# A change to a kernel

A Trainium2 kernel in Tile for eight cores. Each change is traced through the code before it is run; then its result is given, and at the end why.

## The inputs

From the reference program:

~~~python
kernel_name = 'mk_seq_postln_d2_jaxref_r4_0cb0ba'
~~~

The reference program's inputs, by name, type and shape, before any split over the cores:

~~~text
L0_attn_x: bfloat16 [8, 512, 256]
L0_attn_Wqkv: bfloat16 [256, 768]
L0_attn_bqkv: bfloat16 [768]
L0_attn_Wout: bfloat16 [256, 256]
L0_attn_bout: bfloat16 [256]
L0_ffn_base_W: bfloat16 [256, 256]
L0_ffn_base_b: bfloat16 [256]
L0_ffn_shared_A: bfloat16 [16, 256]
L0_ffn_shared_B: bfloat16 [256, 16]
L0_ffn_routed_A: bfloat16 [6, 16, 256]
L0_ffn_routed_B: bfloat16 [6, 256, 16]
L0_ffn_router_W: bfloat16 [6, 256]
L0_ffn_router_b: bfloat16 [6]
L1_attn_w_qkv: bfloat16 [256, 768]
L1_attn_w_proj: bfloat16 [256, 256]
L1_attn_b_proj: bfloat16 [256]
L1_ffn_router_w: bfloat16 [256, 8]
L1_ffn_router_b: bfloat16 [8]
L1_ffn_sw1: bfloat16 [256, 512]
L1_ffn_sb1: bfloat16 [512]
L1_ffn_sw2: bfloat16 [512, 256]
L1_ffn_sb2: bfloat16 [256]
L1_ffn_rw1: bfloat16 [8, 256, 512]
L1_ffn_rb1: bfloat16 [8, 512]
L1_ffn_rw2: bfloat16 [8, 512, 256]
L1_ffn_rb2: bfloat16 [8, 256]
~~~

## The kernel

This version passes the check below. Lines that stand in the diff are not repeated here, as marked.

~~~python
import contextlib
import numpy as np
import ml_dtypes
import concourse.bass as bass
from concourse import mybir
BF = mybir.dt.bfloat16
F32 = mybir.dt.float32
U32 = mybir.dt.uint32
ACT = mybir.ActivationFunctionType
ALU = mybir.AluOpType
AX = mybir.AxisListType
PSUM = bass.MemoryType.PSUM
bf16 = ml_dtypes.bfloat16
def input_shard_spec():
    return {"L0_attn_x": (("core_a", "core_b", "hbm"), None, None)}
def _split3(v):
    v = np.asarray(v, np.float64)
    a = v.astype(bf16).astype(np.float64)
    b = (v - a).astype(bf16).astype(np.float64)
    c = (v - a - b).astype(bf16).astype(np.float64)
    return a, b, c
def _consts():
    start = 2.0 ** (-(2.0 ** -1))
    slopes = np.asarray([start ** i for i in range(16)], np.float32).astype(np.float64)
    pos = np.arange(512)
    mv = np.stack([pos % 128, pos // 128 * 128, np.ones(512), np.ones(512)])
    st = np.zeros((4, 2, 4, 4, 32))
    for g in range(4):
        for h in range(4):
            a = _split3(4.0 * slopes[4 * g + h])
            for r in range(3):
                st[0, 0, g, h, 16 + r] = 1.0
                st[1, 0, g, h, 19 + r] = 1.0
                st[2, 0, g, h, 22 + r] = a[r]
                st[2, 0, g, h, 25 + r] = a[r]
                st[2, 1, g, h, 16 + r] = -a[r]
                st[2, 1, g, h, 19 + r] = -a[r]
                st[0, 1, g, h, 22 + r] = 1.0
                st[1, 1, g, h, 25 + r] = 1.0
    i = np.arange(128)
    ed = np.exp(-slopes[None, :, None] * np.abs(i[:, None, None] - i[None, None, :]))
# ... lines 42 to 51 stand in the diff
    return mv, st, ed, one, sgn
def kernel(tc, ins, outs):
    nc = tc.nc
    out = outs[0]
    V, S, G, T, D = nc.vector, nc.scalar, nc.gpsimd, nc.tensor, nc.sync
    mv_n, st_n, ed_n, one_n, sg_n = _consts()
    tmv = nc.inline_tensor(mv_n.astype(bf16), name="c_mv")
    tst = nc.inline_tensor(st_n.astype(bf16), name="c_st")
    ted = nc.inline_tensor(ed_n.astype(bf16), name="c_ed")
    ton = nc.inline_tensor(one_n.astype(bf16), name="c_on")
    misc = np.zeros((128, 16), np.float32)
    misc[:, 0:8] = np.arange(8)[None]
    misc[:, 8:9] = sg_n
# ... lines 65 to 71 stand in the diff
        ps = stk.enter_context(tc.tile_pool(name="ps", bufs=2, space=PSUM))
        xin = ins["L0_attn_x"].rearrange("b (t p) d -> p (b t) d", p=128)
        xs = cp.tile([128, 4, 256], BF, name="xs")
        D.dma_start(out=xs[:], in_=xin)
# ... lines 76 to 85 stand in the diff
        D.dma_start(out=cst[0:3, :, :, :, 0:16], in_=tst[0:3, :, :, :, 0:16])
        D.dma_start(out=cst[3:4, :, :, :, 0:16],
                    in_=ins["L0_attn_bqkv"][0:512].rearrange("(o a g h r) -> o a g h r", o=1, a=2, g=4, h=4))
        cmv = cp.tile([4, 512], BF, name="cmv")
        S.dma_start(out=cmv[:], in_=tmv[:, :])
        ms = cp.tile([128, 16], F32, name="ms")
        S.dma_start(out=ms[:], in_=tms[:, :])
        iota8, sgn, mhalf, epst = ms[:, 0:8], ms[:, 8:9], ms[:, 9:10], ms[:, 10:11]
        bv = cp.tile([128, 256], BF, name="bv")
        D.dma_start(out=bv[:], in_=ins["L0_attn_bqkv"][512:768].partition_broadcast(128))
# ... lines 96 to 107 stand in the diff
        G.memset(ra[:], 0.0)
        D.dma_start(out=ra[0:6, :], in_=ins["L0_ffn_router_W"][:, :])
        D.dma_start(out=ra[8:24, :], in_=ins["L0_ffn_shared_A"][:, :])
        D.dma_start(out=ra[24:120, :], in_=ins["L0_ffn_routed_A"].rearrange("e r d -> (e r) d"))
        rb = cp.tile([128, 2, 7, 16], BF, name="rb")
        D.dma_start(out=rb[:, :, 0, :], in_=ins["L0_ffn_shared_B"].rearrange("(k p) r -> p k r", p=128))
        for k in range(2):
            D.dma_start(out=rb[:, k, 1:7, :],
# ... lines 116 to 127 stand in the diff
        D.dma_start(out=wpj[:], in_=ins["L1_attn_w_proj"].rearrange("(k p) n -> p k n", p=128))
        bp = cp.tile([128, 256], BF, name="bp")
        D.dma_start(out=bp[:], in_=ins["L1_attn_b_proj"][:].partition_broadcast(128))
        rtw = cp.tile([128, 2, 8], BF, name="rtw")
        D.dma_start(out=rtw[:], in_=ins["L1_ffn_router_w"].rearrange("(k p) n -> p k n", p=128))
        r1 = cp.tile([36, 128], BF, name="r1")
        D.dma_start(out=r1[0:32, :], in_=ins["L1_ffn_rb1"].rearrange("e (h p) -> (e h) p", p=128))
        D.dma_start(out=r1[32:36, :], in_=ins["L1_ffn_sb1"].rearrange("(h p) -> h p", p=128))
        r2 = cp.tile([9, 256], BF, name="r2")
        D.dma_start(out=r2[0:8, :], in_=ins["L1_ffn_rb2"][:, :])
        D.dma_start(out=r2[8:9, :], in_=ins["L1_ffn_sb2"][None, :])
        ew1 = cp.tile([128, 9, 2, 512], BF, name="ew1")
        ew2 = cp.tile([128, 9, 4, 256], BF, name="ew2")
        for e in range(9):
            a = ins["L1_ffn_rw1"][e] if e < 8 else ins["L1_ffn_sw1"]
            b = ins["L1_ffn_rw2"][e] if e < 8 else ins["L1_ffn_sw2"]
            D.dma_start(out=ew1[:, e], in_=a.rearrange("(k p) n -> p k n", p=128))
            D.dma_start(out=ew2[:, e], in_=b.rearrange("(k p) n -> p k n", p=128))
        wqp = cp.tile([128, 2, 2, 4, 4, 32], BF, name="wqp")
        V.memset(wqp[:].rearrange("p a k g h r -> p (a k g h r)").bitcast(U32), 0)
# ... lines 148 to 154 stand in the diff
            t = mt(tag)[:].bitcast(BF)
            o = 0
            m = srcs[0].shape[1]
            for s_ in srcs:
                kk = s_.shape[0]
                T.transpose(t[0:m, o:o + kk], s_, ident[0:kk, 0:kk])
                o += kk
            i_ = t[0:m, 0:o]
            if len(dst.shape) == 3:
                i_ = i_.rearrange("p (a b) -> p a b", a=dst.shape[1])
            ecopy(eng, out=dst, in_=i_)
        xT = cp.tile([128, 2, 512], BF, name="xT")
        for k in range(2):
            tp(xT[:, k, :], [xs[:, t, 128 * k:128 * k + 128] for t in range(4)], (V, S)[k], ("o", "m")[k])
        for a in (1, 0):
            for k in range(2):
                ecopy((V, G)[a], out=wqp[:, a, k, :, :, 0:16],
                      in_=wqkv[:, k, 256 * a:256 * a + 256].rearrange("p (g h r) -> p g h r", g=4, h=4))
        qa = [cp.tile([128, 512], BF, name=f"qa{g}") for g in range(4)]
        km = [cp.tile([128, 512], BF, name=f"km{g}") for g in range(4)]
        kp = [cp.tile([128, 512], BF, name=f"kp{g}") for g in range(4)]
        def qkproj(g, first=False):
            for a, dst in ((1, km[g]), (0, qa[g])):
                p_ = mt("o" if first else "m")
                for k in range(2):
                    T.matmul(p_[:], lhsT=wqp[:, a, k, g].rearrange("p h r -> p (h r)"), rhs=xT[:, k, :],
                             start=(k == 0), stop=False)
                T.matmul(p_[:], lhsT=cst[:, a, g].rearrange("p h r -> p (h r)"), rhs=cmv[:], start=False, stop=True)
                ecopy(S if (first and a == 0) else V, out=dst[:], in_=p_[:])
                if a:
                    (V if first else G).tensor_scalar(out=kp[g][:], in0=dst[:], scalar1=sgn, scalar2=None, op0=ALU.mult)
        def vproj(J):
            p_ = mt("m")
            for k in range(2):
                T.matmul(p_[:, 0:256], lhsT=xT[:, k, 128 * J:128 * J + 128], rhs=wqkv[:, k, 512:768],
                         start=(k == 0), stop=(k == 1))
            V.tensor_tensor(out=vaug[:, J, :, 0:16], in0=p_[:, 0:256].rearrange("p (h r) -> p h r", r=16),
                            in1=bv[:].rearrange("p (h r) -> p h r", r=16), op=ALU.add)
        w0 = cp.tile([128, 2, 256], BF, name="w0")
        ra_t = cp.tile([128, 2, 120], BF, name="ra_t")
        rb_t = cp.tile([112, 256], BF, name="rb_t")
        b1t = cp.tile([128, 36], F32, name="b1t")
        def prep_late():
            for k in range(2):
                tp(w0[:, k, :], [bw[:, o, 128 * k:128 * k + 128] for o in range(2)], V)
# ... lines 200 to 265 stand in the diff
            ix = wp.tile([128, 8], U32, tag="ix", name="ix")
            xf = wp.tile([128, 2], F32, tag="xf", name="xf")
            mk = wp.tile([128, 8], F32, tag="mk", name="mk")
            e_ = wp.tile([128, 8], F32, tag="e_", name="e_")
            em = wp.tile([128, 8], F32, tag="em", name="em")
            s_ = wp.tile([128, 2], F32, tag="ssum", name="ssum")
            V.max(out=m8[:], in_=lg)
            V.tensor_scalar(out=nm[:], in0=m8[:, 0:1], scalar1=-1.0, scalar2=None, op0=ALU.mult)
            S.activation(out=e_[:], in_=lg, func=ACT.Exp, bias=nm[:], accum_out=s_[:, 0:1])
            V.max_index(out=ix[:], in_max=m8[:], in_values=lg)
            V.tensor_copy(out=xf[:], in_=ix[:, 0:2])
            V.tensor_scalar(out=mk[:], in0=iota8, scalar1=xf[:, 0:1], scalar2=None, op0=ALU.is_equal)
            V.scalar_tensor_tensor(out=mk[:], in0=iota8, scalar=xf[:, 1:2], in1=mk[:], op0=ALU.is_equal, op1=ALU.add)
# ... lines 279 to 306 stand in the diff
            G.memset(w7[:, 0:1], 1.0)
            V.scalar_tensor_tensor(out=rv[:], in0=s_[:, 0:1], scalar=1e-6, in1=s_[:, 1:2], op0=ALU.mult, op1=ALU.add)
            V.reciprocal(out=rv[:], in_=rv[:])
            V.tensor_scalar(out=w7[:, 1:7], in0=em[:, 0:6], scalar1=rv[:], scalar2=None, op0=ALU.mult)
# ... lines 311 to 393 stand in the diff
            G.tensor_copy(out=wtb[t][:, 0:8], in_=wts[t][:, 0:8])
# ... lines 395 to 413 stand in the diff
                y_ = mt("o")
                for i, t in enumerate(ts):
                    for b in range(4):
                        T.matmul(y_[:, 256 * i:256 * i + 256], lhsT=h_[:, b, 128 * i:128 * i + 128], rhs=ew2[:, e, b, :],
                                 start=(b == 0), stop=(b == 3 and e < 8))
                    if e == 8:
                        T.matmul(y_[:, 256 * i:256 * i + 256], lhsT=wT[t][:], rhs=r2[:], start=False, stop=True)
                for i, t in enumerate(ts):
                    yi = y_[:, 256 * i:256 * i + 256]
                    if e < 8:
                        V.scalar_tensor_tensor(out=acc[t][:], in0=yi, scalar=wts[t][:, e:e + 1],
                                               in1=(x3 if e == 0 else acc)[t][:], op0=ALU.mult, op1=ALU.add)
                    else:
                        V.tensor_tensor(out=acc[t][:], in0=yi, in1=acc[t][:], op=ALU.add)
            first(0)
            for e in range(9):
                if e < 8:
                    first(e + 1)
                if e == 0 and hook:
                    hook()
                second(e)
                if e == 4:
# ... lines 436 to 482 stand in the diff
~~~

## The check

Each version is built for the chip and then run in the instruction-level simulator with its race detector on. The run must end, and the outputs must be finite and agree with the reference within bounds. A version can fail by a data race, a semaphore race, a deadlock, NaN or inf, wrong values, a read of memory that it has not written, or a refusal by the build. The simulator fills memory that was never written with NaN and refuses most reads of bytes that still belong to an earlier tile. Tile gives a tile its slot at its first write; tiles of one tag take their slots in the order in which the code first writes them, while other ready work may be reordered; a deadlock over slots is found when the kernel is built. The race detector takes semaphore waits and drains, with what follows from them, as order. Queue order serves between TensorE's matmuls and transposes, except in the row-tile case below; on another engine it does not order a compute instruction's write after an earlier compute instruction's read, whatever the distance. It also counts as data races, when nothing orders them, two engines on one PSUM bank and 32-partition quadrant, reads included; two matmuls from different row tiles of one tiling mode into one bank and quadrant; and two Pool instructions in which different Q7 cores both read or both write the same 16 partitions, the cores being counted from each operand's start partition. A wait on an engine's compute instruction covers its earlier compute instructions. Most reads of SBUF or PSUM bytes last written under another tensor's name are refused, padding included.

## Change 1, to the kernel above

~~~diff
--- before.py
+++ after.py
@@ -42,10 +42,7 @@
     ident = np.eye(128)
     bd = np.kron(np.eye(8), np.ones((16, 16)))
     bdc = np.kron(np.eye(8), np.ones((16, 1)))
-    dsel = np.zeros((128, 4, 32))
-    for g in range(4):
-        dsel[:, g, g::4] = 1.0
-    one = np.concatenate([ident, bd, bdc, dsel.reshape(128, 128)], 1)
+    one = np.concatenate([ident, bd, bdc], 1)
     sgn = np.ones((128, 1))
     for h in range(4):
         sgn[32 * h + 16:32 * h + 32] = -1.0
@@ -65,7 +62,6 @@
     misc[:, 9] = -0.5
     misc[:, 10] = 1e-5
     tms = nc.inline_tensor(misc, name="c_ms")
-    padr = nc.inline_tensor(np.full((1, 2), -1e30).astype(bf16), name="c_pad")
     with contextlib.ExitStack() as stk:
         cp = stk.enter_context(tc.tile_pool(name="cp", bufs=1))
         wp = stk.enter_context(tc.tile_pool(name="wp", bufs=3))
@@ -76,10 +72,9 @@
         wqkv = cp.tile([128, 2, 768], BF, name="wqkv")
         wv_ = ins["L0_attn_Wqkv"].rearrange("(k p) n -> p k n", p=128)
         S.dma_start(out=wqkv[:, :, 0:512], in_=wv_[:, :, 0:512])
-        on = cp.tile([128, 392], BF, name="on")
+        on = cp.tile([128, 264], BF, name="on")
         D.dma_start(out=on[:], in_=ton[:, :])
         ident, bdm, bdc = on[:, 0:128], on[:, 128:256], on[:, 256:264]
-        dsel = on[:, 264:392].rearrange("p (g c) -> p g c", g=4)
         S.dma_start(out=wqkv[:, :, 512:768], in_=wv_[:, :, 512:768])
         cst = cp.tile([4, 2, 4, 4, 32], BF, name="cst")
         D.dma_start(out=cst[:, :, :, :, 16:32], in_=tst[:, :, :, :, 16:32])
@@ -96,12 +91,10 @@
         ed = cp.tile([128, 16, 128], BF, name="ed")
         for g in range(4):
             D.dma_start(out=ed[:, 4 * g:4 * g + 4, :], in_=ted[:, 4 * g:4 * g + 4, :])
-        wo = cp.tile([128, 4, 256], BF, name="wo")
-        G.memset(wo[:], 0.0)
-        wov = ins["L0_attn_Wout"].rearrange("(g h r) d -> h r g d", g=4, h=4)
-        for h in range(4):
-            D.dma_start(out=wo[32 * h:32 * h + 16, :, :], in_=wov[h])
-        D.dma_start(out=wo[16:17, 0, :], in_=ins["L0_attn_bout"][None, :])
+        wo = cp.tile([128, 2, 256], BF, name="wo")
+        D.dma_start(out=wo[:], in_=ins["L0_attn_Wout"].rearrange("(k p) n -> p k n", p=128))
+        bo = cp.tile([128, 256], BF, name="bo")
+        D.dma_start(out=bo[:], in_=ins["L0_attn_bout"][:].partition_broadcast(128))
         bw = cp.tile([128, 2, 256], BF, name="bw")
         D.dma_start(out=bw[:], in_=ins["L0_ffn_base_W"].rearrange("(k p) n -> p k n", p=128))
         ra = cp.tile([128, 256], BF, name="ra")
@@ -116,12 +109,10 @@
                         in_=ins["L0_ffn_routed_B"][:, 128 * k:128 * k + 128, :].rearrange("e p r -> p e r"))
         bb = cp.tile([128, 256], BF, name="bb")
         D.dma_start(out=bb[:], in_=ins["L0_ffn_base_b"][:].partition_broadcast(128))
-        rbi = cp.tile([1, 16], BF, name="rbi")
-        D.dma_start(out=rbi[:, 0:6], in_=ins["L0_ffn_router_b"][None, :])
-        D.dma_start(out=rbi[:, 6:8], in_=padr[:, :])
-        D.dma_start(out=rbi[:, 8:16], in_=ins["L1_ffn_router_b"][None, :])
-        onr = cp.tile([1, 128], BF, name="onr")
-        G.memset(onr[:], 1.0)
+        rbi = cp.tile([128, 16], BF, name="rbi")
+        G.memset(rbi[:], -1e30)
+        D.dma_start(out=rbi[:, 0:6], in_=ins["L0_ffn_router_b"][:].partition_broadcast(128))
+        D.dma_start(out=rbi[:, 8:16], in_=ins["L1_ffn_router_b"][:].partition_broadcast(128))
         w1 = cp.tile([128, 2, 768], BF, name="w1")
         D.dma_start(out=w1[:], in_=ins["L1_attn_w_qkv"].rearrange("(k p) n -> p k n", p=128))
         wpj = cp.tile([128, 2, 256], BF, name="wpj")
@@ -148,7 +139,7 @@
         vaug = cp.tile([128, 4, 16, 32], BF, name="vaug")
         G.memset(vaug[:], 1.0)
         def mt(tag="m"):
-            return ps.tile([128, 512], F32, tag=tag, name="mt_" + tag, bufs={"m": 1, "o": 2, "d": 1}.get(tag, 2))
+            return ps.tile([128, 512], F32, tag=tag, name="mt_" + tag, bufs=2)
         def ecopy(eng, **kw):
             (eng.copy if eng is S else eng.tensor_copy)(**kw)
         def tp(dst, srcs, eng, tag="m"):
@@ -200,66 +191,76 @@
                 tp(ra_t[:, k, :], [ra[0:120, 128 * k:128 * k + 128]], V)
             tp(rb_t[:], [rb[:, k].rearrange("p e r -> p (e r)") for k in range(2)], V)
             tp(b1t[:], [r1[0:36, :]], V)
-        att = cp.tile([128, 4, 512], BF, name="att")
-        units = [(qq, g, pp) for qq in range(4) for g in range(4) for pp in range(2)]
+        attok = [cp.tile([128, 16, 16], BF, name=f"attok{t}") for t in range(4)]
+        dens = cp.tile([128, 4, 16], F32, name="dens")
+        units = [(qq, g, jp) for q0 in (0, 2) for g in range(4) for qq in (q0, q0 + 1) for jp in range(2)]
         ptiles, otiles = {}, {}
         def emit_s(u):
-            qq, g, pp = u
-            s_ = ps.tile([128, 2, 4, 128], F32, tag="s", name="s", bufs=2)
+            qq, g, jp = u
+            s_ = ps.tile([128, 2, 2, 2, 128], F32, tag="s", name="s", bufs=2)
             qs = slice(128 * qq, 128 * qq + 128)
-            for J in range(4):
+            for jj in range(2):
+                J = 2 * jp + jj
                 ks = slice(128 * J, 128 * J + 128)
-                for hh in range(2):
-                    r = 32 * (2 * pp + hh)
-                    n = 16 if J == qq else 32
-                    kk = km if J <= qq else kp
-                    T.matmul(s_[:, hh, J, :], lhsT=kk[g][r:r + n, ks], rhs=qa[g][r:r + n, qs], start=True, stop=True)
-            p_ = wp.tile([128, 2, 4, 128], BF, tag="p", name="p", bufs=4)
+                n = 16 if J == qq else 32
+                kk = km if J <= qq else kp
+                for h in (0, 2, 1, 3):
+                    T.matmul(s_[:, h // 2, jj, h % 2, :], lhsT=kk[g][32 * h:32 * h + n, ks],
+                             rhs=qa[g][32 * h:32 * h + n, qs], start=True, stop=True)
+            p_ = wp.tile([128, 2, 2, 2, 128], BF, tag="p", name="p", bufs=5)
             S.activation(out=p_[:], in_=s_[:], func=ACT.Exp, scale=0.25)
-            h0 = 4 * g + 2 * pp
-            eng = G if u != units[-1] else V
-            eng.tensor_tensor(out=p_[:, :, qq, :], in0=p_[:, :, qq, :], in1=ed[:, h0:h0 + 2, :], op=ALU.mult)
+            if qq // 2 == jp:
+                eng = G if u not in units[-4:] else V
+                pd = p_[:, :, qq % 2, :, :]
+                eng.tensor_tensor(out=pd, in0=pd,
+                                  in1=ed[:, 4 * g:4 * g + 4, :].rearrange("p (a b) q -> p a b q", a=2), op=ALU.mult)
             ptiles[u] = p_
         def emit_pv(u):
-            qq, g, pp = u
+            qq, g, jp = u
             if qq not in otiles:
-                otiles[qq] = (mt("o"), mt("d"))
-            o_, d_ = otiles[qq]
+                otiles[qq] = mt("o")
+            o_ = otiles[qq]
             p_ = ptiles.pop(u)
-            Js = [J for J in range(4) if J != qq] + [qq]
-            for n, J in enumerate(Js):
-                for hh in range(2):
-                    h = 2 * pp + hh
+            for jj in ((1, 0) if (qq // 2 == jp and qq % 2 == 0) else (0, 1)):
+                J = 2 * jp + jj
+                for h in range(4):
+                    if jp == 0:
+                        st = jj == (1 if (qq == 0) else 0)
+                        sp = False
+                    else:
+                        st = False
+                        sp = jj == (0 if (qq == 2) else 1)
                     T.matmul(o_[32 * h:32 * h + 32, 128 * g:128 * g + 128], lhsT=vaug[:, J, 4 * g + h, :],
-                             rhs=p_[:, hh, J, :], start=(n == 0), stop=(n == 3), tile_position=(0, 32 * h))
-            for n, J in enumerate(Js):
-                for hh in range(2):
-                    h = 2 * pp + hh
-                    T.matmul(d_[32 * h:32 * h + 32, 0:128], lhsT=dsel[:, g, :],
-                             rhs=p_[:, hh, J, :], start=(g == 0 and n == 0), stop=(g == 3 and n == 3),
-                             tile_position=(0, 32 * h))
-        def norm(qq):
-            o_, d_ = otiles.pop(qq)
-            rc = wp.tile([128, 128], F32, tag="rc", name="rc")
-            rbc = wp.tile([128, 4, 128], F32, tag="rbc", name="rbc")
-            V.reciprocal(out=rc[:], in_=d_[:, 0:128])
-            for g in range(4):
-                V.stream_shuffle(out=rbc[:, g, :], in_=rc[:], mask=[g] * 32)
-            V.tensor_tensor(out=att[:, :, 128 * qq:128 * qq + 128], in0=o_[:].rearrange("p (g q) -> p g q", g=4),
-                            in1=rbc[:], op=ALU.mult)
-        def layernorm(r_, dst, fast):
+                             rhs=p_[:, h // 2, jj, h % 2, :], start=st, stop=sp, tile_position=(0, 32 * h))
+        def norm(qq, gp, fast):
+            o_ = otiles[qq]
+            oe = wp.tile([128, 256], BF, tag="oe", name="oe")
+            ecopy(S if fast else V, out=oe[:], in_=o_[:, 256 * gp:256 * gp + 256])
+            t_ = mt("m")[:].bitcast(BF)
+            for i in range(2):
+                T.transpose(t_[:, 128 * i:128 * i + 128], oe[:, 128 * i:128 * i + 128], ident)
+            tv = t_[:, 0:256].rearrange("p (h c) -> p h c", c=32)
+            rc = wp.tile([128, 8], F32, tag="rcn", name="rcn")
+            V.reciprocal(out=rc[:], in_=tv[:, :, 16])
+            V.tensor_tensor(out=attok[qq][:, 8 * gp:8 * gp + 8, :], in0=tv[:, :, 0:16],
+                            in1=rc[:].unsqueeze(2).broadcast_to([128, 8, 16]), op=ALU.mult)
+            V.tensor_copy(out=dens[:, qq, 8 * gp:8 * gp + 8], in_=tv[:, :, 16])
+        def stats(r_, shift=None):
             bs = wp.tile([128, 6], F32, tag="bs", name="bs")
             mv = wp.tile([128, 2], F32, tag="mv", name="mv")
-            rs = wp.tile([128, 1], F32, tag="rs", name="rs")
+            rs = wp.tile([128, 1], F32, tag="rs", name="rs", bufs=5)
             V.bn_stats(out=bs[:], in_=r_)
             V.bn_aggr(out=mv[:], in_=bs[:])
-            if fast:
-                S.activation(out=rs[:], in_=mv[:, 1:2], func=ACT.Ln, bias=epst)
-                S.activation(out=rs[:], in_=rs[:], func=ACT.Exp, scale=-0.5)
-            else:
-                G.tensor_tensor(out=rs[:], in0=mv[:, 1:2], in1=epst, op=ALU.add)
-                G.tensor_tensor(out=rs[:], in0=rs[:], in1=mhalf, op=ALU.pow)
+            V.tensor_scalar(out=rs[:], in0=mv[:, 1:2], scalar1=1e-5, scalar2=None, op0=ALU.add)
+            G.tensor_tensor(out=rs[:], in0=rs[:], in1=mhalf, op=ALU.pow)
+            return mv, rs
+        def layernorm(r_, dst):
+            mv, rs = stats(r_)
             V.tensor_scalar(out=dst, in0=r_, scalar1=mv[:, 0:1], scalar2=rs[:], op0=ALU.subtract, op1=ALU.mult)
+        def center(r_, dst):
+            mv, rs = stats(r_)
+            V.tensor_scalar(out=dst, in0=r_, scalar1=mv[:, 0:1], scalar2=None, op0=ALU.subtract)
+            return rs
         def top2(lg):
             m8 = wp.tile([128, 8], F32, tag="m8", name="m8")
             nm = wp.tile([128, 1], F32, tag="nm", name="nm")
@@ -279,28 +280,34 @@
             V.scalar_tensor_tensor(out=em[:], in0=e_[:], scalar=1.0, in1=mk[:], op0=ALU.mult, op1=ALU.mult,
                                    accum_out=s_[:, 1:2])
             return em, s_
-        def bigs(name):
-            return [cp.tile([128, 256], BF, name=f"{name}_{t}") for t in range(4)], \
-                   [cp.tile([128, 2, 128], BF, name=f"{name}T_{t}") for t in range(4)]
-        x1, x1T = bigs("x1")
-        x2, x2T = bigs("x2")
+        x2 = [cp.tile([128, 256], BF, name=f"x2_{t}") for t in range(4)]
         x3 = [cp.tile([128, 256], BF, name=f"x3_{t}") for t in range(4)]
         x3T = [cp.tile([128, 2, 256], BF, name=f"x3T_{h}") for h in range(2)]
+        xsb = cp.tile([128, 4, 256], F32, name="xsb")
+        x2b = [cp.tile([128, 256], F32, name=f"x2b_{t}") for t in range(4)]
+        kq = [cp.tile([128, 512], BF, name=f"kq{t}") for t in range(4)]
+        qT = [cp.tile([128, 2, 128], BF, name=f"qT{t}") for t in range(4)]
+        va = [cp.tile([128, 2, 129], BF, name=f"va{t}") for t in range(4)]
         def l0_tail(t, fast):
-            ts = slice(128 * t, 128 * t + 128)
-            tags = ["o", "s2", "m", "o"] if fast else ["m"] * 4
+            ev = S if fast else V
+            aT = wp.tile([128, 2, 128], BF, tag="aT", name="aT")
+            tp(aT[:], [attok[t][:, 8 * k:8 * k + 8, :].rearrange("p h c -> p (h c)") for k in range(2)], ev, "m")
             p_ = mt("m")
-            for g in range(4):
-                T.matmul(p_[:, 0:256], lhsT=att[:, g, ts], rhs=wo[:, g, :], start=(g == 0), stop=(g == 3))
+            for k in range(2):
+                T.matmul(p_[:, 0:256], lhsT=aT[:, k, :], rhs=wo[:, k, :], start=(k == 0), stop=(k == 1))
             rr = wp.tile([128, 256], F32, tag="rr", name="rr")
-            V.tensor_tensor(out=rr[:], in0=p_[:, 0:256], in1=xs[:, t, :], op=ALU.add)
-            layernorm(rr[:], x1[t][:], fast)
-            tp(x1T[t][:], [x1[t][:, 128 * k:128 * k + 128] for k in range(2)], V, "o" if fast else "m")
-            pr = mt("m")
-            for k in range(2):
-                T.matmul(pr[:, 0:120], lhsT=x1T[t][:, k, :], rhs=ra_t[:, k, :], start=(k == 0), stop=False)
-            T.matmul(pr[:, 0:8], lhsT=onr[:], rhs=rbi[:, 0:8], start=False, stop=True)
-            em, s_ = top2(pr[:, 0:8])
+            V.tensor_tensor(out=rr[:], in0=p_[:, 0:256], in1=xsb[:, t, :], op=ALU.add)
+            xc = wp.tile([128, 256], BF, tag="xc", name="xc")
+            rs = center(rr[:], xc[:])
+            xcT = wp.tile([128, 2, 128], BF, tag="xcT", name="xcT")
+            tp(xcT[:], [xc[:, 128 * k:128 * k + 128] for k in range(2)], ev, "m")
+            pr = mt("o" if fast else "m")
+            for k in range(2):
+                T.matmul(pr[:, 0:120], lhsT=xcT[:, k, :], rhs=ra_t[:, k, :], start=(k == 0), stop=(k == 1))
+            p2 = mt("m")
+            lg = wp.tile([128, 8], F32, tag="lg", name="lg")
+            V.scalar_tensor_tensor(out=lg[:], in0=pr[:, 0:8], scalar=rs[:], in1=rbi[:, 0:8], op0=ALU.mult, op1=ALU.add)
+            em, s_ = top2(lg[:])
             hs = wp.tile([128, 112], BF, tag="hs", name="hs")
             rv = wp.tile([128, 1], F32, tag="rv", name="rv")
             w7 = wp.tile([128, 7], F32, tag="w7", name="w7")
@@ -311,83 +318,97 @@
             V.tensor_tensor(out=hs[:].rearrange("p (e r) -> p e r", r=16),
                             in0=pr[:, 8:120].rearrange("p (e r) -> p e r", r=16),
                             in1=w7[:].unsqueeze(2).broadcast_to([128, 7, 16]), op=ALU.mult)
+            hT = wp.tile([112, 128], BF, tag="hT", name="hT")
+            tp(hT[:], [hs[:]], ev, "o" if fast else "m")
+            for k in range(2):
+                T.matmul(p2[:, 0:256], lhsT=xcT[:, k, :], rhs=w0[:, k, :], start=(k == 0), stop=False)
+            for k in range(2):
+                T.matmul(p2[:, 128 * k:128 * k + 128], lhsT=xcT[:, k, :], rhs=ident, start=False, stop=False)
+            T.matmul(p2[:, 0:256], lhsT=hT[:], rhs=rb_t[:], start=False, stop=True)
             r2_ = wp.tile([128, 256], F32, tag="rr", name="rr2")
-            G.tensor_tensor(out=r2_[:], in0=x1[t][:], in1=bb[:], op=ALU.add)
-            hT = wp.tile([112, 128], BF, tag="hT", name="hT")
-            tp(hT[:], [hs[:]], V, "o" if fast else "m")
-            p2 = mt("m")
-            for k in range(2):
-                T.matmul(p2[:, 0:256], lhsT=x1T[t][:, k, :], rhs=w0[:, k, :], start=(k == 0), stop=False)
-            T.matmul(p2[:, 0:256], lhsT=hT[:], rhs=rb_t[:], start=False, stop=True)
-            V.tensor_tensor(out=r2_[:], in0=p2[:, 0:256], in1=r2_[:], op=ALU.add)
-            layernorm(r2_[:], x2[t][:], fast)
-            tp(x2T[t][:], [x2[t][:, 128 * k:128 * k + 128] for k in range(2)], V, "o" if fast else "m")
-        kq = [cp.tile([128, 512], BF, name=f"kq{t}") for t in range(4)]
-        va = [cp.tile([128, 2, 129], BF, name=f"va{t}") for t in range(4)]
+            V.scalar_tensor_tensor(out=r2_[:], in0=p2[:, 0:256], scalar=rs[:], in1=bb[:], op0=ALU.mult, op1=ALU.add)
+            yc = wp.tile([128, 256], BF, tag="xc", name="yc")
+            rs2 = center(r2_[:], yc[:])
+            ycT = wp.tile([128, 2, 128], BF, tag="xcT", name="ycT")
+            tp(ycT[:], [yc[:, 128 * k:128 * k + 128] for k in range(2)], ev, "m")
+            pk = mt("m")
+            for k in range(2):
+                T.matmul(pk[:, 256:512], lhsT=ycT[:, k, :], rhs=w1[:, k, 256:512], start=(k == 0), stop=(k == 1))
+            pv = mt("o" if fast else "m")
+            for k in range(2):
+                T.matmul(pv[:, 0:256], lhsT=ycT[:, k, :], rhs=w1[:, k, 512:768], start=(k == 0), stop=(k == 1))
+            for k in range(2):
+                T.matmul(pk[:, 0:256], lhsT=ycT[:, k, :], rhs=w1[:, k, 0:256], start=(k == 0), stop=(k == 1))
+            a_ = wp.tile([128, 512], F32, tag="ea", name="ea")
+            b_ = wp.tile([128, 512], F32, tag="eb", name="eb")
+            for c in ((slice(256, 512), slice(0, 256)) if fast else (slice(0, 512),)):
+                V.tensor_scalar(out=a_[:, c], in0=pk[:, c], scalar1=rs2[:], scalar2=0.0, op0=ALU.mult, op1=ALU.min)
+                S.activation(out=b_[:, c], in_=a_[:, c], func=ACT.Exp)
+                if fast:
+                    S.activation(out=a_[:, c], in_=pk[:, c], func=ACT.Relu, scale=rs2[:])
+                else:
+                    V.tensor_scalar(out=a_[:, c], in0=pk[:, c], scalar1=rs2[:], scalar2=0.0, op0=ALU.mult, op1=ALU.max)
+                V.tensor_tensor(out=kq[t][:, c], in0=a_[:, c], in1=b_[:, c], op=ALU.add)
+                if c.start:
+                    V.tensor_scalar(out=va[t][:, :, 0:128], in0=pv[:, 0:256].rearrange("p (f c) -> p f c", f=2),
+                                    scalar1=rs2[:], scalar2=None, op0=ALU.mult)
+            if not fast:
+                V.tensor_scalar(out=va[t][:, :, 0:128], in0=pv[:, 0:256].rearrange("p (f c) -> p f c", f=2),
+                                scalar1=rs2[:], scalar2=None, op0=ALU.mult)
+            tp(qT[t][:], [kq[t][:, 128 * k:128 * k + 128] for k in range(2)], ev, "m")
+            G.tensor_scalar(out=x2b[t][:], in0=yc[:], scalar1=rs2[:], scalar2=None, op0=ALU.mult)
+            G.tensor_tensor(out=x2b[t][:], in0=x2b[t][:], in1=bp[:], op=ALU.add)
         for t in range(4):
             G.memset(va[t][:], 1.0)
-        def l1_kvq(t, fast):
-            p_ = mt("m")
-            for k in range(2):
-                T.matmul(p_[:, 0:256], lhsT=x2T[t][:, k, :], rhs=w1[:, k, 256:512], start=(k == 0), stop=(k == 1))
+        kvm = cp.tile([128, 2, 136], BF, name="kvm")
+        kvp = {}
+        def l1_kv(ts_, first, last):
+            if first:
+                kvp[0] = ps.tile([128, 2, 512], F32, tag="s", name="kvp", bufs=2)
+            p_ = kvp[0]
             for f in range(2):
-                for k in range(2):
-                    T.matmul(p_[:, 256 + 128 * f:384 + 128 * f], lhsT=w1[:, k, 128 * f:128 * f + 128],
-                             rhs=x2T[t][:, k, :], start=(k == 0), stop=(k == 1))
-            a_ = wp.tile([128, 512], F32, tag="ea", name="ea")
-            b_ = wp.tile([128, 512], F32, tag="eb", name="eb")
-            S.activation(out=a_[:], in_=p_[:], func=ACT.Relu, scale=-1.0)
-            S.activation(out=b_[:], in_=a_[:], func=ACT.Exp, scale=-1.0)
-            V.scalar_tensor_tensor(out=kq[t][:], in0=p_[:], scalar=0.0, in1=b_[:], op0=ALU.max, op1=ALU.add)
-            pv = mt("o" if fast else "m")
-            for k in range(2):
-                T.matmul(pv[:, 0:256], lhsT=x2T[t][:, k, :], rhs=w1[:, k, 512:768], start=(k == 0), stop=(k == 1))
-            V.tensor_copy(out=va[t][:, :, 0:128], in_=pv[:, 0:256].rearrange("p (f c) -> p f c", f=2))
-        kvm = cp.tile([128, 2, 136], BF, name="kvm")
-        def l1_kv():
-            for f in range(2):
-                p_ = mt(("o", "m")[f])
-                for t in range(4):
-                    T.matmul(p_[:, 0:129], lhsT=kq[t][:, 128 * f:128 * f + 128], rhs=va[t][:, f, :],
-                             start=(t == 0), stop=(t == 3))
-                V.tensor_scalar(out=kvm[:, f, 128:136], in0=bdc, scalar1=p_[:, 128:129], scalar2=None, op0=ALU.mult)
-                V.tensor_tensor(out=kvm[:, f, 0:128], in0=p_[:, 0:128], in1=bdm, op=ALU.mult)
+                for t in ts_:
+                    T.matmul(p_[:, f, 0:129], lhsT=kq[t][:, 256 + 128 * f:384 + 128 * f], rhs=va[t][:, f, :],
+                             start=(first and t == ts_[0]), stop=(last and t == ts_[-1]))
+            if last:
+                for f in range(2):
+                    V.tensor_scalar(out=kvm[:, f, 128:136], in0=bdc, scalar1=p_[:, f, 128:129], scalar2=None,
+                                    op0=ALU.mult)
+                    V.tensor_tensor(out=kvm[:, f, 0:128], in0=p_[:, f, 0:128], in1=bdm, op=ALU.mult)
         wts = [cp.tile([128, 9], F32, name=f"wts{t}") for t in range(4)]
         wtb = [cp.tile([128, 9], BF, name=f"wtb{t}") for t in range(4)]
         wT = [cp.tile([9, 128], BF, name=f"wT{t}") for t in range(4)]
         for t in range(4):
             G.memset(wtb[t][:], 1.0)
-        def l1_tail(t, fast=True):
-            yp = ps.tile([128, 2, 4, 128], F32, tag="s", name="yp", bufs=2)
+        def l1_tail(t):
+            yp = mt("o")
             for f in range(2):
-                T.matmul(yp[:, 0].rearrange("p a b -> p (a b)")[:, 136 * f:136 * f + 136], lhsT=kq[t][:, 256 + 128 * f:384 + 128 * f],
-                         rhs=kvm[:, f, :], start=True, stop=True)
-            ypv = yp[:, 0].rearrange("p a b -> p (a b)")[:, 0:272].rearrange("p (f c) -> p f c", f=2)
+                T.matmul(yp[:, 136 * f:136 * f + 136], lhsT=qT[t][:, f, :], rhs=kvm[:, f, :], start=True, stop=True)
+            ypv = yp[:, 0:272].rearrange("p (f c) -> p f c", f=2)
             rc = wp.tile([128, 2, 8], F32, tag="rcy", name="rcy")
             V.reciprocal(out=rc[:], in_=ypv[:, :, 128:136])
             y_ = wp.tile([128, 256], BF, tag="y_", name="y_")
-            for f in range(2):
-                V.tensor_tensor(out=y_[:, 128 * f:128 * f + 128].rearrange("p (h e) -> p h e", e=16),
-                                in0=ypv[:, f, 0:128].rearrange("p (h e) -> p h e", e=16),
-                                in1=rc[:, f].unsqueeze(2).broadcast_to([128, 8, 16]), op=ALU.mult)
+            V.tensor_tensor(out=y_[:].rearrange("p (f h e) -> p f h e", f=2, e=16),
+                            in0=ypv[:, :, 0:128].rearrange("p f (h e) -> p f h e", e=16),
+                            in1=rc[:].unsqueeze(3).broadcast_to([128, 2, 8, 16]), op=ALU.mult)
             yT = wp.tile([128, 2, 128], BF, tag="yT", name="yT")
-            tp(yT[:], [y_[:, 128 * k:128 * k + 128] for k in range(2)], S, "o")
+            tp(yT[:], [y_[:, 128 * k:128 * k + 128] for k in range(2)], S, "m")
+            p_ = mt("o")
+            for k in range(2):
+                T.matmul(p_[:, 0:256], lhsT=yT[:, k, :], rhs=wpj[:, k, :], start=(k == 0), stop=(k == 1))
             rr = wp.tile([128, 256], F32, tag="rr", name="rr3")
-            G.tensor_tensor(out=rr[:], in0=x2[t][:], in1=bp[:], op=ALU.add)
-            p_ = mt("o")
-            for k in range(2):
-                T.matmul(p_[:, 0:256], lhsT=yT[:, k, :], rhs=wpj[:, k, :], start=(k == 0), stop=(k == 1))
-            V.tensor_tensor(out=rr[:], in0=p_[:, 0:256], in1=rr[:], op=ALU.add)
-            layernorm(rr[:], x3[t][:], fast)
+            V.tensor_tensor(out=rr[:], in0=p_[:, 0:256], in1=x2b[t][:], op=ALU.add)
+            layernorm(rr[:], x3[t][:])
             tp(x3T[t // 2][:, :, 128 * (t % 2):128 * (t % 2) + 128],
                [x3[t][:, 128 * k:128 * k + 128] for k in range(2)], S, "m")
         def router1(t):
             xt = x3T[t // 2][:, :, 128 * (t % 2):128 * (t % 2) + 128]
-            pr = mt("d")
-            for k in range(2):
-                T.matmul(pr[:, 0:8], lhsT=xt[:, k, :], rhs=rtw[:, k, :], start=(k == 0), stop=False)
-            T.matmul(pr[:, 0:8], lhsT=onr[:], rhs=rbi[:, 8:16], start=False, stop=True)
-            em, s_ = top2(pr[:, 0:8])
+            pr = mt("o")
+            for k in range(2):
+                T.matmul(pr[:, 0:8], lhsT=xt[:, k, :], rhs=rtw[:, k, :], start=(k == 0), stop=(k == 1))
+            lg = wp.tile([128, 8], F32, tag="lg", name="lg1")
+            V.tensor_tensor(out=lg[:], in0=pr[:, 0:8], in1=rbi[:, 8:16], op=ALU.add)
+            em, s_ = top2(lg[:])
             rv = wp.tile([128, 1], F32, tag="rv", name="rv1")
             V.reciprocal(out=rv[:], in_=s_[:, 0:1])
             V.tensor_scalar(out=wts[t][:, 0:8], in0=em[:], scalar1=rv[:], scalar2=None, op0=ALU.mult)
@@ -395,19 +416,20 @@
         acc = [cp.tile([128, 256], F32, name=f"acc{t}") for t in range(4)]
         every = [cp.tile([128, 8, 256], BF, name=f"every{t}") for t in range(4)]
         fin = [cp.tile([128, 256], BF, name=f"fin{t}") for t in range(4)]
-        def moe(qh, hook=None):
-            ts = (2 * qh, 2 * qh + 1)
+        def moe(ts, hook=None):
+            nt = len(ts)
+            N = 128 * nt
+            xq = x3T[ts[0] // 2][:, :, 128 * (ts[0] % 2):128 * (ts[0] % 2) + N]
             hb = {}
             def first(e):
-                s_ = ps.tile([128, 2, 4, 128], F32, tag="s", name="sh", bufs=2)
-                s4 = s_[:].rearrange("p a b c -> p (a b c)").rearrange("p (b n) -> p b n", b=4)
-                h_ = wp.tile([128, 4, 256], BF, tag="h", name="h")
+                s_ = ps.tile([128, 4, N], F32, tag="s", name="sh", bufs=2)
+                h_ = wp.tile([128, 4, N], BF, tag="h", name="h")
                 for b in range(4):
                     for k in range(2):
-                        T.matmul(s4[:, b, :], lhsT=ew1[:, e, k, 128 * b:128 * b + 128],
-                                 rhs=x3T[qh][:, k, :], start=(k == 0), stop=(k == 1))
+                        T.matmul(s_[:, b, :], lhsT=ew1[:, e, k, 128 * b:128 * b + 128],
+                                 rhs=xq[:, k, :], start=(k == 0), stop=(k == 1))
                 for b in range(4):
-                    S.activation(out=h_[:, b, :], in_=s4[:, b, :], func=ACT.Gelu, bias=b1t[:, 4 * e + b:4 * e + b + 1])
+                    S.activation(out=h_[:, b, :], in_=s_[:, b, :], func=ACT.Gelu, bias=b1t[:, 4 * e + b:4 * e + b + 1])
                 hb[e] = h_
             def second(e):
                 h_ = hb.pop(e)
@@ -436,47 +458,47 @@
                     for t in ts:
                         tp(wT[t][:], [wtb[t][:]], V, "m")
             for t in ts:
-                layernorm(acc[t][:], fin[t][:], False)
+                layernorm(acc[t][:], fin[t][:])
         qkproj(0, True)
+        G.tensor_tensor(out=xsb[:], in0=xs[:], in1=bo[:].unsqueeze(1).broadcast_to([128, 4, 256]), op=ALU.add)
         pend = []
+        def pv_next():
+            v = pend.pop(0)
+            emit_pv(v)
+            qq, g, jp = v
+            if jp == 1 and g % 2 == 1:
+                norm(qq, g // 2, qq == 3 and g == 3)
         for n, u in enumerate(units):
             emit_s(u)
-            if n < 4:
-                vproj(n)
-            if n in (0, 2, 4):
-                qkproj(n // 2 + 1)
+            if n < 2:
+                vproj(2 * n)
+                vproj(2 * n + 1)
+            if n in (1, 5, 9):
+                qkproj(n // 4 + 1)
             pend.append(u)
-            if len(pend) > 1 and n >= 4:
-                while len(pend) > 1:
-                    v = pend.pop(0)
-                    emit_pv(v)
-                    if v[1] == 3 and v[2] == 1:
-                        norm(v[0])
-            if n == 8:
+            if n >= 3:
+                while len(pend) > (2 if n < 28 else 1):
+                    pv_next()
+            if n == 11:
                 prep_late()
-            if n in (11, 19, 27):
-                l0_tail(n // 8 - 1, False)
-                l1_kvq(n // 8 - 1, False)
-        emit_pv(pend.pop(0))
-        norm(3)
+            if n in (18, 23, 30):
+                l0_tail({18: 0, 23: 1, 30: 2}[n], False)
+        while pend:
+            pv_next()
+        l1_kv((0, 1, 2), True, False)
         l0_tail(3, True)
-        l1_kvq(3, True)
-        l1_kv()
-        l1_tail(0)
-        l1_tail(1)
-        router1(0)
-        router1(1)
-        l1_tail(2)
-        l1_tail(3)
-        router1(2)
-        router1(3)
+        l1_kv((3,), False, True)
+        for t in range(4):
+            l1_tail(t)
+        for t in range(4):
+            router1(t)
         ov = out.rearrange("r (t p) d -> p r t d", p=128)
         with tc.collective(replica_groups=[list(range(8))], shared_outs=[e[:] for e in every], sems=4) as cc:
-            for qh in range(2):
-                moe(qh)
-                for t in (2 * qh, 2 * qh + 1):
+            for ts in ((0, 1), (2,), (3,)):
+                moe(ts)
+                for t in ts:
                     cc.remote_dma_broadcast_einops(every[t][:], fin[t][:], remote_sem=cc.sems[t],
                                                    repeat="R p d -> S p R d")
-                for t in (2 * qh, 2 * qh + 1):
+                for t in ts:
                     cc.wait_inc(cc.sems[t], 16, acquire=[every[t][:]])
                     (D if t % 2 else S).dma_start(out=ov[:, :, t, :], in_=every[t][:])
~~~

### Trace

1. Hunks in order.
- Constants and loads: `dsel` and `padr` go, and `on` becomes [128, 264]. `wo` becomes [128, 2, 256]. `bo` is new. `rbi` becomes [128, 16] with a memset under two broadcasts, and `onr` goes.
- `mt`: all tags get `bufs=2`, and tag "d" is no longer used.
- `units`, `emit_s`, `emit_pv`, `norm`: a unit is now (qq, g, jp). The "s" tile is [128, 2, 2, 2, 128] F32 and holds four heads by two key blocks. `d_` goes, so denominators come from column 16 of the transposed output.
- `stats`, `layernorm`, `center`: replace the two-way layernorm.
- `l0_tail`: absorbs `l1_kvq`. It adds `lg`, `qT`, `x2b` and `xsb`.
- `l1_kv`: accumulates in `kvp`, tag "s".
- `l1_tail`, `router1`, `moe`: new tags and N per call.
- Schedule: `pv_next`, and new trip numbers.

2. PSUM space. Tag "s": 2·2·2·128·4 = 4096 bytes, two banks, two slots, so four banks. `kvp` is 2·512·4 = 4096 and `sh` at N = 256 is 4096, so the maximum stays. Tags "m" and "o" take one bank each with two slots, so four banks. The total is eight of eight. It fits.

3. Loads. Is `rbi[:, 6:8]` read before it is written? `G.memset(rbi[:], -1e30)` covers it, and the DMAs then write 0:6 and 8:16 under the same name. `pr` columns 6 and 7 come from `ra` rows 6 and 7, which `G.memset(ra[:], 0.0)` clears, so the logits there are -1e30, finite. `on` has width 128+128+8 = 264, equal to its tile. `wo` is written whole, and `bo` is written before `xsb` reads it. Nothing remains open here.

4. `emit_s`, the banks. `s_[:, h // 2, jj, h % 2, :]`: the first free index has a stride of 2·2·128·4 = 2048 bytes, one bank. Head 0 and head 1 therefore go to bank 0 of the tile, and heads 2 and 3 to bank 1. Within bank 0, jj = 0 gives head 0 bytes 0 to 511 and head 1 bytes 512 to 1023; jj = 1 gives the next 1024 bytes.

5. `emit_s`, the row tiles. `lhsT=kk[g][32 * h:32 * h + n, ks]` and `rhs=qa[g][32 * h:32 * h + n, qs]` start at partitions 0, 32, 64 and 96, with n = 32 or 16. The Trainium skill's TensorE page says the row position follows the operands' start partition in strips of 32, so head h is row tile h. The output spans all 128 partitions, so every quadrant is shared.
First trip, u = (0, 0, 0), jj = 0, J = 0, n = 16: head 0 writes bank 0 from row 0, head 2 writes bank 1 from row 64, head 1 writes bank 0 from row 32, head 3 writes bank 1 from row 96. Then jj = 1, n = 32 repeats the same banks.
Middle trip, u = (0, 2, 1), J = 2 and 3: `kp` and n = 32, same placement. Last trip, u = (3, 3, 1): J = 2 with n = 32, J = 3 with n = 16, same placement again.

6. Does the order `(0, 2, 1, 3)` separate heads 0 and 1? Only one matmul, head 2 into the other bank, stands between them. All four have the same operand sources, already waited for, and no engine reads the tile until `S.activation(out=p_[:], in_=s_[:], ...)` after all eight. Nothing makes TensorE wait between them. The skill's PSUM page states that different row tiles are not able to access the same bank at the same time, that software must synchronise them, and that two such writes into one bank and quadrant raise a collision or give wrong sums. Matmul queue order is excepted across row tiles by the check.

7. Does Tile close it? Its bank tracker serializes pairs from two engines; two TensorE instructions get queue order only, which does not suffice across row tiles. Nor does n = 16 against 32 change the tiling mode within one jj: heads 0 and 1 at one J both have the same n. The removed code avoided this, since `s_[:, hh, J, :]` had 4·128·4 = 2048 bytes per hh and a bank received one head only, r = 32·(2·pp + hh). The new layout does not, so this pair is unordered from the first unit on.

8. `emit_pv`. All matmuls have K = 128, one row tile; head h goes to quadrant h. For qq = 0, jp = 0 the order is (1, 0) and start falls on jj = 1, the first. For qq = 1 start falls on jj = 0, also the first. For qq = 2, jp = 1 the order is (1, 0) with stop on jj = 0, the last. For qq = 3 stop is jj = 1. Start at g = 1 clears bits for the quadrant, but g = 0 has finished both jp by then, so the sums survive.

9. "o" slots. Units go qq 0 and 1 together, then 2 and 3, two live tiles against two slots. `l0_tail` at n = 18, 23 and 30 is not fast, so it uses "m" only. The fast call comes after `while pend`. `norm` reads half of an `o_` bank while PV fills the other half; those are two engines on one tile, which Tile orders.

10. `l0_tail`. `p2` is created early but gets its slot at its first write, after `hT`, so it does not hold "m" meanwhile. `pk` columns 256:512 finish before the start on 0:256 clears bits. The scale `rs` is applied once to `p2`, whose hidden part and identity part are both unscaled, so the values agree; `rv` is in printed lines and adds no rs.

11. `kvp`. f selects separate banks; start falls on t = 0 and stop on t = 3. One "s" slot is held while `l0_tail(3, True)` uses none. No cycle.

12. Weighing. The row-tile pair in `emit_s` is present in all 32 units on every schedule and comes before any output is compared. No other step leaves a fault open. The forecast is a data race reported on the PSUM bank of the first score tile, between heads 0 and 1 (and likewise 2 and 3).

Verdict before the run: it fails with a data race (chance of passing: 5 in 100).

### Result

The version failed with a data race.

~~~text
concourse.bass_interp.WorkerRaceCondition: Worker process crashed during simulation: 1 (exit code 1), 2 (exit code 1), 3 (exit code 1), 4 (exit code 1), 5 (exit code 1), 6 (exit code 1), 7 (exit code 1), 8 (exit code 1)
Worker 1 raised bass_rust.PsumBankConflict: PSUM bank conflict (core 0): PE WRITE(s_294) and the earlier PE WRITE(s_294) both use PSUM bank 4, partitions 0-31, and nothing orders them: the earlier instruction is PE instruction #38 and engine PE is only synchronized with PE instructions through #30. PSUM collision: two Tensor Engine matmuls from different row tiles (stationary operands at SBUF partitions 0 and 32, tiling mode 32x128) write the same PSUM bank quadrant (partitions 0-127 and 0-127) without ordering. The PE array runs different row tiles of one tiling mode concurrently; on trn2 thi [cut]
Prior Instruction I-295 :  PE Matmult wait:S[Activation_88]>=2 out=[dt.float32@s_294_set:[[1024, 128], [1, 128]]] in=[dt.bfloat16@qa0_201_set:[[512, 16], [1, 128]], dt.bfloat16@km0_205_set:[[512, 16], [1, 128]]] start_tensor_calc=True stop_tensor_calc=True tile_size=(32, 128) tile_position=(0, 0) ldweights=False  layer=timed_kernel
Current Instruction I-297 :  PE Matmult out=[dt.float32@s_294_set+128:[[1024, 128], [1, 128]]] in=[dt.bfloat16@qa0_201_set+16384:[[512, 16], [1, 128]], dt.bfloat16@km0_205_set+16384:[[512, 16], [1, 128]]] start_tensor_calc=True stop_tensor_calc=True tile_size=(32, 128) tile_position=(32, 0) ldweights=False  layer=timed_kernel
Prior Instruction Traceback:
File "kernel.py", line 472, in kernel
emit_s(u)
File "kernel.py", line 208, in emit_s
T.matmul(s_[:, h // 2, jj, h % 2, :], lhsT=kk[g][32 * h:32 * h + n, ks],
~~~

## Trying a fix

Steps 4 to 7 found this. The prior I-295, PE #38, is head 0 at tile_position (0, 0); the current I-297 is head 1 at (32, 0), output `s_294_set+128`. Both use bank 4, with PE synchronized only through #30. Each bank must hold one head.

~~~diff
--- before.py
+++ after.py
@@ -197,40 +197,33 @@
         ptiles, otiles = {}, {}
         def emit_s(u):
-            qq, g, jp = u
-            s_ = ps.tile([128, 2, 2, 2, 128], F32, tag="s", name="s", bufs=2)
+            qq, g, pp = u
+            s_ = ps.tile([128, 2, 4, 128], F32, tag="s", name="s", bufs=2)
             qs = slice(128 * qq, 128 * qq + 128)
-            for jj in range(2):
-                J = 2 * jp + jj
+            for J in range(4):
                 ks = slice(128 * J, 128 * J + 128)
                 n = 16 if J == qq else 32
                 kk = km if J <= qq else kp
-                for h in (0, 2, 1, 3):
-                    T.matmul(s_[:, h // 2, jj, h % 2, :], lhsT=kk[g][32 * h:32 * h + n, ks],
+                for hh in range(2):
+                    h = 2 * pp + hh
+                    T.matmul(s_[:, hh, J, :], lhsT=kk[g][32 * h:32 * h + n, ks],
                              rhs=qa[g][32 * h:32 * h + n, qs], start=True, stop=True)
-            p_ = wp.tile([128, 2, 2, 2, 128], BF, tag="p", name="p", bufs=5)
+            p_ = wp.tile([128, 2, 4, 128], BF, tag="p", name="p", bufs=5)
             S.activation(out=p_[:], in_=s_[:], func=ACT.Exp, scale=0.25)
-            if qq // 2 == jp:
-                eng = G if u not in units[-4:] else V
-                pd = p_[:, :, qq % 2, :, :]
-                eng.tensor_tensor(out=pd, in0=pd,
-                                  in1=ed[:, 4 * g:4 * g + 4, :].rearrange("p (a b) q -> p a b q", a=2), op=ALU.mult)
+            h0 = 4 * g + 2 * pp
+            eng = G if u not in units[-4:] else V
+            pd = p_[:, :, qq, :]
+            eng.tensor_tensor(out=pd, in0=pd, in1=ed[:, h0:h0 + 2, :], op=ALU.mult)
             ptiles[u] = p_
         def emit_pv(u):
-            qq, g, jp = u
+            qq, g, pp = u
             if qq not in otiles:
                 otiles[qq] = mt("o")
             o_ = otiles[qq]
             p_ = ptiles.pop(u)
-            for jj in ((1, 0) if (qq // 2 == jp and qq % 2 == 0) else (0, 1)):
-                J = 2 * jp + jj
-                for h in range(4):
-                    if jp == 0:
-                        st = jj == (1 if (qq == 0) else 0)
-                        sp = False
-                    else:
-                        st = False
-                        sp = jj == (0 if (qq == 2) else 1)
+            for n, J in enumerate([J for J in range(4) if J != qq] + [qq]):
+                for hh in range(2):
+                    h = 2 * pp + hh
                     T.matmul(o_[32 * h:32 * h + 32, 128 * g:128 * g + 128], lhsT=vaug[:, J, 4 * g + h, :],
-                             rhs=p_[:, h // 2, jj, h % 2, :], start=st, stop=sp, tile_position=(0, 32 * h))
+                             rhs=p_[:, hh, J, :], start=(n == 0), stop=(n == 3), tile_position=(0, 32 * h))
         def norm(qq, gp, fast):
             o_ = otiles[qq]
~~~

Four key blocks of 512 bytes fill one bank, so each of a tile's two banks receives one head and one row tile. The tile stays at 4096 bytes, and the unit order, trip numbers and `norm` calls stand. Each output group now starts and stops inside one unit, after all four `vproj` calls. The main risk is a fault in the rewritten tails that the early stop hid, or bf16 rounding of the denominators. Chance of passing: 80 in 100.

The patched version passed the check.

The run confirms that one head per bank within a score tile removes the conflict, and no second fault showed; the patched version was not run on a chip. The patch cures the fault. It gives up units of four heads by two key blocks and the accumulation of a head's output over two units. "Each bank must hold one head" is too strong: a real wait between the two row tiles would also serve.

## Why change 1 failed

The rule that decides the case is in the message and on the Trainium skill's PSUM page: matmuls from different row tiles of one tiling mode must not write one bank and quadrant at the same time, and software has to order them. Before the change each bank of a score tile took the matmuls of one head only, so no two row tiles met in one bank of a tile.

The fault is real on a chip: the skill page reports error 1004 for such writes at four or more fp32 columns; here there are 128.

The trace in hindsight. Steps 4 to 7 decided it and hold.

The failing version built, so no deadlock over slots was found, but its run stopped at the first conflict. The patched version keeps the unit order, the trip numbers, `norm`, `l0_tail` and `l1_kv` as they were, and its pass bears out steps 9 to 11 for those lines. Step 8's start and stop scheme over two units was replaced by the repair and remains not run. The `rv` lines that step 10 leaned on are printed, in the kernel and in the diff.

To carry over. When a change regroups heads in a score tile, compute the byte stride of each free index and check that no PSUM bank and 32-partition quadrant takes matmuls from different row tiles of one tiling mode, unless a wait or an explicit drain orders them.
